# A change to a kernel

A Trainium2 kernel in raw Bass. Each change is traced through the code before it is run; then its result is given, and at the end why.

## The inputs

From the reference program:

~~~python
kernel_name = 'mk_hybrid_d1_jaxref_r8_f259c6'
~~~

The reference program's inputs, by name, type and shape:

~~~text
L0_attn_a_x: float32 [16, 256, 128]
L0_attn_a_head_dim_mask: int32 [128]
L0_attn_a_w_q: float32 [128, 128]
L0_attn_a_w_k: float32 [128, 128]
L0_attn_a_w_v: float32 [128, 128]
L0_attn_a_w_o: float32 [128, 128]
L0_attn_b_attn_W: float32 [128, 384]
L0_attn_b_attn_b: float32 [384]
L0_attn_b_out_W: float32 [128, 128]
L0_attn_b_out_b: float32 [128]
L0_ffn_router_w: float32 [128, 8]
L0_ffn_w1: float32 [8, 128, 512]
L0_ffn_b1: float32 [8, 512]
L0_ffn_w2: float32 [8, 512, 128]
L0_ffn_b2: float32 [8, 128]
L0_ffn_sw1: float32 [128, 512]
L0_ffn_sb1: float32 [512]
L0_ffn_sw2: float32 [512, 128]
L0_ffn_sb2: float32 [128]
~~~

## The kernel

This version passes the check below. Parts that the changes do not touch are left out, as marked.

~~~python
import math
from contextlib import ExitStack
import concourse.bass as bass
from concourse import mybir
ALU = mybir.AluOpType
ACT = mybir.ActivationFunctionType
AX = mybir.AxisListType
F32 = mybir.dt.float32
BF16 = mybir.dt.bfloat16
F32R = mybir.dt.float32r
I32 = mybir.dt.int32
U32 = mybir.dt.uint32
P = 128
SEQS, SEQ, D = 16, 256, 128
T = SEQS * SEQ
NT = T // P
PAIRS = SEQS // 2
E, F = 8, 512
# ... lines 19 to 21 left out
CHUNKS = CAP // P // CH
NCH = E * CHUNKS
PIECES = T // (CH * P)
FRONT = (10, 10)
ITEMS = PIECES + NCH
# ... lines 27 to 40 left out
HEADS, HD = 16, 8
# ... lines 42 to 45 left out
LEAD, SECOND, PLACED = 5, 8, 5
LIMITS, GATES = 7, 14
START = 4
# ... lines 49 to 60 left out
def valid(pair):
    return 0 <= pair < PAIRS
# ... lines 63 to 67 left out
def build(nc, x_in, hd_mask, w_q, w_k, w_v, w_o, attn_W, attn_b, out_W, out_b, router_w,
          w1, b1, w2, b2, sw1, sb1, sw2, sb2, out):
    with ExitStack() as ctx:
        def sb(name, shape, dt=F32):
            return ctx.enter_context(nc.sbuf_tensor(name, shape, dt))
        def sem(name):
            return ctx.enter_context(nc.semaphore(name))
# ... lines 75 to 78 left out
        bank = [ctx.enter_context(nc.psum_tensor(f"bank{k}", [P, 512], F32)) for k in range(8)]
        ident = sb("ident", [P, P])
        before = sb("before", [P, P], BF16)
# ... lines 82 to 95 left out
        bias_rows = sb("bias_rows", [38, P]); bias_T = sb("bias_T", [P, 38])
# ... lines 97 to 146 left out
        S = Signals()
        S.const_pool = sem("const_pool")
        S.const_dve = sem("const_dve")
        S.x_head = sem("x_head")
        S.x_second = sem("x_second")
        S.x_tail = sem("x_tail")
        S.w_in = sem("w_in")
        S.wqkv_in = sem("wqkv_in")
        S.w_moe_in = sem("w_moe_in")
        S.bias_in = sem("bias_in")
        S.bias_tr = sem("bias_tr")
        S.bias_set = sem("bias_set")
        S.w_tr = sem("w_tr")
        S.w_trs = sem("w_trs")
        S.wfold_mm = sem("wfold_mm")
        S.wfold = sem("wfold")
        S.zero_set = sem("zero_set")
        S.slots_zeroed = sem("slots_zeroed")
        S.rows_zeroed = sem("rows_zeroed")
        S.bdk_zeroed = sem("bdk_zeroed")
        S.key_mask = sem("key_mask")
        S.key_mask_in = sem("key_mask_in")
        S.query_mask = sem("query_mask")
        S.query_mask_out = sem("query_mask_out")
        S.ln_stats = sem("ln_stats")
        S.ln_mv = sem("ln_mv")
        S.ln_ve = sem("ln_ve")
        S.ln_rstd = sem("ln_rstd")
        S.xn_ready = sem("xn_ready")
        S.xn_tr = sem("xn_tr")
        S.xnT_ready = sem("xnT_ready")
        S.gv_done = sem("gv_done")
        S.gT_ready = sem("gT_ready")
        S.v_ready = sem("v_ready")
        S.scores_done = sem("scores_done")
        S.max_ready = sem("max_ready")
        S.probs_ready = sem("probs_ready")
        S.probs_tr = sem("probs_tr")
        S.pT_ready = sem("pT_ready")
        S.y_done = sem("y_done")
        S.rsum_ready = sem("rsum_ready")
        S.attn_added = sem("attn_added")
        S.ln2_stats = sem("ln2_stats")
        S.ln2_mv = sem("ln2_mv")
        S.ln2_ve = sem("ln2_ve")
        S.ln2_rstd = sem("ln2_rstd")
        S.ln_nb = sem("ln_nb")
        S.ln2_nb = sem("ln2_nb")
        S.ln_nm = sem("ln_nm")
        S.ln2_nm = sem("ln2_nm")
        S.xn2_ready = sem("xn2_ready")
        S.xn2_tr = sem("xn2_tr")
        S.xn2T_ready = sem("xn2T_ready")
        S.logits_done = sem("logits_done")
        S.lead = sem("lead")
        S.exped = sem("exped")
        S.second = sem("second")
        S.counts_done = sem("counts_done")
        S.placed = sem("placed")
        S.limits = sem("limits")
        S.gated = sem("gated")
        S.slots1 = sem("slots1")
        S.slots2_even = sem("slots2_even")
        S.slots2_odd = sem("slots2_odd")
        S.xg_used = sem("xg_used")
        S.row_set = sem("row_set")
        S.xT_hi = sem("xT_hi")
        S.xT_ready = sem("xT_ready")
        S.w1_hi = sem("w1_hi")
        S.sw1_split = sem("sw1_split")
        S.w1_split = sem("w1_split")
        S.bias_added = sem("bias_added")
        S.h_done = sem("h_done")
        S.h_ready = sem("h_ready")
        S.yo_done = sem("yo_done")
        S.yo_ready = sem("yo_ready")
        S.w1_in0 = sem("w1_in0")
        S.w1_in1 = sem("w1_in1")
        S.y_in0 = sem("y_in0")
        S.y_in1 = sem("y_in1")
        S.comb = sem("comb")
        S.y_used = sem("y_used")
        S.tail_scaled = sem("tail_scaled")
        S.diag_set = sem("diag_set")
        S.tail_mm = sem("tail_mm")
        S.tail_half_dve = sem("tail_half_dve")
        S.tail_dve = sem("tail_dve")
        S.stored = sem("stored")
        S.wb_in = sem("wb_in")
        S.init_b = sem("init_b")
        S.tb_done = sem("tb_done")
        S.tb_ready = sem("tb_ready")
        S.qk_done = sem("qk_done")
        S.qk32_ready = sem("qk32_ready")
        S.vb_done = sem("vb_done")
        S.vb_ready = sem("vb_ready")
        S.hilo_hi = sem("hilo_hi")
        S.hilo_done = sem("hilo_done")
        S.qks_stored0 = sem("qks_stored0")
        S.qks_stored1 = sem("qks_stored1")
        S.bdk_in0 = sem("bdk_in0")
        S.bdk_in1 = sem("bdk_in1")
        S.qc_in0 = sem("qc_in0")
        S.qc_in1 = sem("qc_in1")
        S.a_done = sem("a_done")
        S.amax_done = sem("amax_done")
        S.negT_done = sem("negT_done")
        S.neg_set = sem("neg_set")
        S.c_done = sem("c_done")
        S.exp_done = sem("exp_done")
        S.aff_done = sem("aff_done")
        S.pv_done = sem("pv_done")
        S.ot_ready = sem("ot_ready")
        S.otr_done = sem("otr_done")
        S.osum_ready = sem("osum_ready")
        S.on_ready = sem("on_ready")
        S.onT_done = sem("onT_done")
        S.onT_ready = sem("onT_ready")
        S.pr_done = sem("pr_done")
        S.xb_added = sem("xb_added")
        S.ob_added = sem("ob_added")
        S.v_set = sem("v_set")
# ... lines 269 to 292 left out
        def _(sp):
# ... lines 294 to 314 left out
            def weights(ge):
                h, e = ge % 2, ge % E
                sm = (S.w1_in0, S.w1_in1)[h]
                if ge >= 2:
                    l, last = (ge - 2) // E, CHUNKS * ((ge - 2) % E) + CHUNKS - 1
                    sp.wait_ge(S.yo_done, item_of_chunk(l, last) + 1)
# ... lines 321 to 416 left out
        def _(pool):
# ... lines 418 to 498 left out
            def dispatch(l, k):
                q, c, j = k // 8, k % 8 // 4, k % 4
                n, t = PAIRS * l + q, 4 * q + j
                if k % 4 == 0:
                    if c == 0:
                        pool.wait_ge(S.placed, PLACED * (n + 1))
# ... lines 505 to 527 left out
            def attn_a():
# ... lines 529 to 546 left out
                for i in range(2, PAIRS):
                    n = 2 * i
                    if i > 2:
                        pool.wait_ge(S.probs_tr, n + 1)
                        row()
                        pool.wait_ge(S.gv_done, min(n + 3, SEQS))
# ... lines 553 to 557 left out
                    pool.wait_ge(S.gv_done, min(n + 4, SEQS))
# ... lines 559 to 580 left out
            def causal(t, par, g):
                U = 2 * GRP * t + GRP * par + g
                first = pt[:, g % 2, 0:2, :].rearrange("p u (j q) -> p (u j) q", j=2)[:, :, 0:P]
                second = pt[:, g % 2, 2, :].rearrange("p (j q) -> p j q", j=4)
# ... lines 585 to 632 left out
        def _(pe):
# ... lines 634 to 645 left out
            pe.matmul(bank[2][:, P:2 * P], wT[:, 2, :], wo_m[:, :], start=True, stop=True).then_inc(S.wfold_mm, 1)
            RT_, GV_, KK_, SC_, PT_, Y_, R_ = bank[0], bank[1], bank[2], bank[3:5], bank[5], bank[6], bank[7]
# ... lines 648 to 673 left out
            def a_probs_transpose(n):
                par = n % 2
                pe.wait_ge(S.probs_ready, n + 1)
                need(pe, S.pT_ready, n)
                for kt in range(2):
                    for q in range(2):
                        m = pe.transpose(PT_[:, kt * SEQ + q * P:kt * SEQ + (q + 1) * P], probs[:, par, q, kt * P:(kt + 1) * P], ident[:, :])
                m.then_inc(S.probs_tr, 1)
            def a_values(n):
                par = n % 2
                pe.wait_ge(S.pT_ready, n + 1)
# ... lines 685 to 691 left out
            def r_transpose(n):
                t = 4 * (n % PAIRS)
                pe.wait_ge(S.xn2_ready, n + 1)
                if n == 0:
                    pe.wait_ge(S.bias_set, 1)
                need(pe, S.lead, LEAD * (n - 1) + 2)
                for j in range(4):
                    m = pe.transpose(R_[:, j * P:(j + 1) * P], xr[:, t + j, 0:D], ident[:, :])
                m.then_inc(S.xn2_tr, 1)
            def r_logits(n):
                t = 4 * (n % PAIRS)
                pe.wait_ge(S.xn2T_ready, n + 1)
                for j in range(4):
                    m = pe.matmul(R_[:, j * E:(j + 1) * E], xnT_all[:, (t + j) * P:(t + j + 1) * P], router[:, :], start=True, stop=True)
                m.then_inc(S.logits_done, 1)
            def counts(n, bk):
                q = n % PAIRS
                pe.wait_ge(S.second, SECOND * (n + 1))
                need(pe, S.placed, PLACED * (n - 1) + 1)
                kk, old, new = counted(bk), acc[:, (n + 1) % 2, :], acc[:, n % 2, :]
                mk = MK[:, 4 * q:4 * q + 4, :].unsqueeze(2).broadcast_to([P, 4, 2, 2 * E])
                pe.matmul(kk.rearrange("p t k e -> p t (k e)"), ones_bf[:, :], base_row[:, :].unsqueeze(1).broadcast_to([P, 4, 32]),
                          start=True, stop=False)
                pe.matmul(kk, before[:, :], mk, start=False, stop=False)
                if q > 0:
                    pe.matmul(kk.rearrange("p t k e -> p (t k) e"), ones_bf[:, :], old.unsqueeze(1).broadcast_to([P, 8, 2 * E]),
                              start=False, stop=False)
                pe.matmul(kk[:, :, 1, 0:E], ones_bf[:, :], new[:, E:2 * E].unsqueeze(1).broadcast_to([P, 4, E]), start=False, stop=False)
                for s in range(1, 4):
                    m = pe.matmul(kk[:, s:4], ones_bf[:, :], mk[:, 0:4 - s], start=False, stop=(s == 3))
                if q == PAIRS - 1:
                    m = pe.matmul(bk[:, 384:400], ones_bf[:, :], new, start=True, stop=True)
                m.then_inc(S.counts_done, 1)
            def attn_a_pair(i):
                n = 2 * i
                if valid(i):
# ... lines 728 to 733 stand in the diff
                    a_values(n)
                if 0 <= n + 3 < SEQS:
                    a_transpose(n + 3)
                if valid(i - 2):
                    counts(i - 2, KK_)
                if valid(i):
                    a_probs_transpose(n + 1)
                if 0 <= n + 2 < SEQS:
# ... lines 742 to 747 stand in the diff
                    r_logits(i - 1)
                if valid(i):
# ... lines 750 to 760 stand in the diff
                if piece_of(l, w) is not None:
                    wt = sw1_hl
                    pe.wait_ge(S.sw1_split, 2)
                else:
                    ge, c = E * l + (w - FRONT[l]) // CHUNKS, w - FRONT[l]
# ... lines 766 to 771 left out
                if w < 2 and l == 0:
                    if w == 0:
                        pe.wait_ge(S.gT_ready, SEQS)
                        pe.wait_ge(S.v_ready, SEQS)
                    else:
                        pe.wait_ge(S.placed, PLACED * (PAIRS - 3) + 1)
                        pe.wait_ge(S.probs_ready, SEQS - 1)
                if w < 2 and l == 1:
                    pe.wait_ge((S.amax_done, S.exp_done)[w], 3 * GRP * SEQS)
# ... lines 781 to 786 left out
            def second_mm(l, w):
                n = ITEMS * l + w
                if piece_of(l, w) is not None:
                    wt = sw2_s
                    pe.wait_ge(S.w_moe_in, 16 * 4)
                else:
                    wt = w2_s[(E * l + (w - FRONT[l]) // CHUNKS) % 2]
                pe.wait_ge(S.h_ready, n + 1)
                need(pe, S.yo_ready, n - 1)
                if w == 0:
                    pe.wait_ge((S.probs_ready, S.ot_ready)[l], SEQS)
                elif w == 1:
                    pe.wait_ge((S.attn_added, S.xb_added)[l], SEQS)
                elif w == 4:
                    pe.wait_ge(S.lead, LEAD * (PAIRS * (l + 1) - 1) + 2)
                for j in range(CH):
                    for f in range(FT):
                        m = pe.matmul(yb(w, l)[:, j * P:(j + 1) * P], hT[:, w % 2, f, j * P:(j + 1) * P], wt[:, f, :],
# ... lines 805 to 824 stand in the diff
                if k == 0:
                    if g == 0:
                        pe.wait_ge((S.qc_in0, S.qc_in1)[par], 64 * t + 64)
                        pe.wait_ge((S.bdk_in0, S.bdk_in1)[par], 16 * 12 * (t + 1))
# ... lines 829 to 841 left out
            def neg_transpose(t, par, g):
# ... lines 843 to 845 left out
                pe.transpose(MB[:, 0:P], negp[:, g % 2, :], ident[:, :]).then_inc(S.negT_done, 1)
# ... lines 847 to 922 left out
            def attn_b_pair(i):
                for h in range(2):
                    for g in range(GRP):
# ... lines 926 to 928 left out
                        if valid(g1[0]):
                            if g == 3 and h == 0 and valid(i - 3):
                                pe.wait_ge(S.placed, PLACED * (PAIRS + i - 3) + 1)
# ... lines 932 to 950 left out
                        if g == 2:
# ... lines 952 to 955 left out
                            if valid(i - 2) and h == 0:
                                r_transpose(PAIRS + i - 2)
                            if valid(i - 2) and h == 1:
                                r_logits(PAIRS + i - 2)
                            if valid(i - 3) and h == 0:
                                pe.wait_ge(S.neg_set, min(2 * GRP * i + g, GRP * SEQS))
                                counts(PAIRS + i - 3, MB)
                        if i == -1 and h == 0 and g == 2:
                            first_mm(0, ITEMS - 1)
                            pe.wait_ge(S.vb_ready, 1)
                            second_mm(0, ITEMS - 2)
                            pe.wait_ge(S.qk32_ready, 1)
                            second_mm(0, ITEMS - 1)
                            pe.wait_ge(S.yo_ready, ITEMS)
                        t, par, gg = shifted_group(i, h, g, -GRP)
                        if g == 3 and valid(t):
                            if valid(i - 2):
                                if h == 0:
                                    pe.wait_ge(S.xn2T_ready, PAIRS + i - 1)
                                else:
                                    pe.wait_ge(S.lead, LEAD * (PAIRS + i - 2) + 2)
                            o_back(t, par)
            def attn_b_end():
# ... lines 979 to 990 left out
                r_transpose(n - 1)
                counts(n - 2, MB)
# ... lines 993 to 996 left out
                r_logits(n - 1)
# ... lines 998 to 1000 left out
                first_mm(1, 0)
                first_mm(1, 1)
                second_mm(1, 0)
                counts(n - 1, MB)
                pe.wait_ge(S.on_ready, SEQS)
                r_transpose(n)
                first_mm(1, 2)
                r_logits(n)
                second_mm(1, 1)
# ... lines 1010 to 1016 stand in the diff
            for i in range(-1, PAIRS):
                attn_b_pair(i)
            attn_b_end()
            moe(1, START, ITEMS)
            second_mm(1, ITEMS - 1)
            pe.wait_ge(S.diag_set, 16)
            pe.wait_ge(S.limits, LIMITS * LAYERS)
            pe.wait_ge(S.xT_ready, ITEMS * LAYERS)
            pe.wait_ge(S.h_ready, ITEMS * LAYERS - 1)
# ... lines 1026 to 1034 left out
        def _(act):
# ... lines 1036 to 1039 left out
            act.dma_start(router[:, :], router_w).then_inc(S.bias_in, 16)
            act.dma_start(bias_rows[0:E * FT, :], b1.rearrange("e (f p) -> (e f) p", p=P)).then_inc(S.bias_in, 16)
            act.dma_start(bias_rows[E * FT:E * FT + FT, :], sb1.rearrange("(f p) -> f p", p=P)).then_inc(S.bias_in, 16)
            qkv_b = attn_b.rearrange("(h c d) -> c h d", c=3, d=8)
            act.dma_start(bias_rows[36:37, :], qkv_b[0:1].rearrange("c h d -> c h d")).then_inc(S.bias_in, 16)
            act.dma_start(bias_rows[37:38, :], qkv_b[1:2].rearrange("c h d -> c h d")).then_inc(S.bias_in, 16)
            act.wait_ge(S.wfold_mm, 1)
            act.activation(m_qk[:, :], bank[2][:, 0:P], ACT.Copy, scale=float(D) ** -0.5)
            act.activation(m_vo[:, :], bank[2][:, P:2 * P], ACT.Copy).then_inc(S.wfold, 1)
            RT_, GV_, SC_, PT_, R_ = bank[0], bank[1], bank[3:5], bank[5], bank[7]
            def xnT_copy(n):
# ... lines 1051 to 1053 left out
                act.activation(xnT[:, n % 2, :], RT_[:, 0:SEQ], ACT.Copy).then_inc(S.xnT_ready, 1)
            def v_copy(n):
                need(act, S.y_done, n - 1)
                act.activation(v_s[:, n % 2, :, :].rearrange("p a d -> p (a d)"), GV_[:, SEQ:2 * SEQ], ACT.Copy).then_inc(S.v_ready, 1)
# ... lines 1058 to 1065 left out
            def g_copy(n):
                act.wait_ge(S.gv_done, n + 1)
                need(act, S.scores_done, n)
                act.activation(gT[:, :], GV_[:, 0:SEQ], ACT.Copy).then_inc(S.gT_ready, 1)
            def p_copy(n):
                act.wait_ge(S.probs_tr, n + 1)
                need(act, S.y_done, n)
                act.activation(pT[:, :, :].rearrange("p a k -> p (a k)"), PT_[:, :], ACT.Copy).then_inc(S.pT_ready, 1)
            def r_copy(n):
                act.wait_ge(S.xn2_tr, n + 1)
                t = 4 * (n % PAIRS)
                act.activation(xnT_all[:, t * P:(t + 4) * P], R_[:, :], ACT.Copy).then_inc(S.xn2T_ready, 1)
            def gate_exps(n):
                q = n % PAIRS
                act.wait_ge(S.lead, LEAD * n + 2)
                act.activation(G[:, 4 * q:4 * q + 4, :], S_[:, :, :], ACT.Exp).then_inc(S.exped, 1)
            def attn_a_pair(i):
                n = 2 * i
                if valid(i):
                    p_copy(n)
                if 0 <= n + 2 < SEQS:
                    g_copy(n + 2)
                if 0 <= n + 1 < SEQS:
                    exps(n + 1)
                if 0 <= n + 2 < SEQS:
                    v_copy(n + 2)
                if 0 <= n + 3 < SEQS:
                    xnT_copy(n + 3)
                if valid(i):
# ... lines 1095 to 1100 stand in the diff
                    exps(n + 2)
                if valid(i - 1):
                    gate_exps(i - 1)
                if 0 <= n + 3 < SEQS:
# ... lines 1105 to 1116 stand in the diff
                b0 = E * FT if p is not None else FT * ((w - FRONT[l]) // CHUNKS)
                act.wait_ge(S.h_done, n + 1)
                need(act, S.yo_done, n - 1)
                for f in range(FT):
# ... lines 1121 to 1126 stand in the diff
                act.wait_ge(S.slots2_odd, 256 * (l + 1))
                if l == 0:
                    act.wait_ge(S.slots_zeroed, 16)
                    act.wait_ge(S.rows_zeroed, 16)
                by_block = x_slots[0:CH * P, :].rearrange("(i r) d -> r i d", r=BLK)
                g = NCH * l
# ... lines 1133 to 1147 stand in the diff
                            diagonal(k)
                    if l == 1 and w in TAIL_SCALE:
                        for q in TAIL_SCALE[w]:
                            scale_tail(q)
            def diagonal(k):
                t = 4 * BY_PE + k // 2
                act.wait_ge(S.gated, GATES * LAYERS)
                act.activation(diag(k), ident[:, :], ACT.Copy, scale=gate[:, k % 2, t:t + 1]).then_inc(S.diag_set, 1)
            def scale_tail(q):
                act.wait_ge(y_back[q], 32)
                act.wait_ge(S.gated, GATES * LAYERS)
                for t in range(4 * q, 4 * q + 4):
                    a = act.activation(y_all[:, 1, t, :], y_all[:, 1, t, :], ACT.Copy, scale=gate[:, 1, t:t + 1])
                a.then_inc(S.tail_scaled, 1)
            AB, CB, OB, MB, XB, ZB = bank[0:2], bank[2:4], bank[4], bank[5], bank[6], bank[7]
            def o_copy(t, par):
# ... lines 1164 to 1166 left out
                act.activation(oT[:, 0:2, :].rearrange("p g t -> p (g t)"), OB[:, :], ACT.Copy).then_inc(S.ot_ready, 1)
            def on_copy(t, par):
# ... lines 1169 to 1171 left out
                act.activation(onT[:, :], XB[:, 0:SEQ], ACT.Copy).then_inc(S.onT_ready, 1)
            def first_rows():
                rows = qk_rows[0].rearrange("(g r) a b t -> r g a b t", g=GRP)
                act.wait_ge(S.qks_stored0, 16)
                for k in range(BY_SP, 12):
                    part, j = divmod(k, 4)
                    act.dma_start(bdk[32 * part + HD * j:32 * part + HD * j + HD, 0, :, j, :].bitcast(F32),
                                  rows[HD * j:HD * j + HD, :, part % 2, 1, :]).then_inc(S.bdk_in0, 16)
                for part in range(3):
                    act.dma_start(qc[32 * part:32 * part + 32, 0, :, :].bitcast(F32), rows[:, :, part // 2, 0, :]).then_inc(S.qc_in0, 16)
            def bt_copy(t, par):
# ... lines 1183 to 1185 left out
                act.activation(xnT[:, par, :], ZB[:, 0:SEQ], ACT.Copy).then_inc(S.tb_ready, 1)
            def qk_bias(t, par):
# ... lines 1188 to 1190 left out
                act.activation(qk32[:, 0, :], XB[:, 0:SEQ], ACT.Identity, bias=bq_s[:, 0:1], scale=HD ** -0.5)
                act.activation(qk32[:, 1, :], XB[:, SEQ:2 * SEQ], ACT.Identity, bias=bias_T[:, 37:38]).then_inc(S.qk32_ready, 1)
            def neg_copy(t, par, g):
                U = 2 * GRP * t + GRP * par + g
                act.wait_ge(S.negT_done, U + 1)
                act.activation(qc[96:P, par, g, 0:P], MB[96:P, 0:P], ACT.Copy)
                act.activation(qc[96:P, par, g, P:SEQ], MB[64:96, 0:P], ACT.Copy).then_inc(S.neg_set, 1)
# ... lines 1198 to 1211 left out
            def norms_b(q):
                act.wait_ge(S.ln_nb, q)
                act.wait_ge(S.tb_done, 2 * q)
                for j in range(4):
                    a = act.activation(xn[:, j, :], x[:, 4 * q + j, :], ACT.Identity, bias=nb[:, j:j + 1],
                                       scale=rstd[:, 4 * q + j:4 * q + j + 1])
                a.then_inc(S.xn_ready, 1)
            def norms_r(q):
# ... lines 1220 to 1224 left out
                for j in range(4):
                    a = act.activation(xr[:, 4 * q + j, 0:D], x[:, 4 * q + j, :], ACT.Identity, bias=nb2[:, j:j + 1],
                                       scale=rstd2[:, j:j + 1])
                a.then_inc(S.xn2_ready, 1)
            def attn_b_pair(i):
                for h in range(2):
                    for g in range(GRP):
# ... lines 1232 to 1241 left out
                        if i == -1 and h == 0 and g == 2:
                            silus(0, ITEMS - 1)
                            first_rows()
                        if g == 3 and h == 0 and valid(i - 2):
                            r_copy(PAIRS + i - 2)
# ... lines 1247 to 1254 left out
                        if g == 3 and h == 1 and valid(i - 2):
                            gate_exps(PAIRS + i - 2)
# ... lines 1257 to 1261 left out
            def attn_b_end():
# ... lines 1263 to 1267 left out
                r_copy(n - 1)
                o_copy(t, 1)
                gate_exps(n - 1)
                on_copy(t, 1)
                silus(1, 0)
                silus(1, 1)
                r_copy(n)
# ... lines 1275 to 1281 stand in the diff
            attn_b_end()
            moe(1, START, ITEMS)
        @block.vector
        def _(dve):
            dve.memset(mask_f[:, :], 0.0).then_inc(S.const_dve, 1)
            dve.memset(xg_all[:, :], 0.0).then_inc(S.zero_set, 1)
            SC_, Y_, R_ = bank[3:5], bank[6], bank[7]
# ... lines 1289 to 1316 left out
            def norm_r(n, j):
                t = 4 * (n % PAIRS) + j
                if j == 0:
                    if n == PAIRS:
                        dve.wait_ge(S.slots1, 512)
                        dve.wait_ge(S.slots2_even, 256)
                        dve.wait_ge(S.slots2_odd, 256)
                    dve.wait_ge(S.ln2_rstd, n + 1)
                a = dve.tensor_scalar(xr[:, t, 0:D], x[:, t, :], mv2[:, j, 0:1], rstd2[:, j:j + 1], ALU.subtract, ALU.mult)
                if j == 3:
                    a.then_inc(S.xn2_ready, 1)
# ... lines 1328 to 1330 left out
            logits = R_[:, 0:4 * E].rearrange("p (t e) -> p t e", t=4)
            def lead(n, k):
                q, done = n % PAIRS, LEAD * n + k
                if k == 0:
                    dve.wait_ge(S.logits_done, n + 1)
                    dve.tensor_reduce(r1[:, :], logits, AX.X, ALU.max).then_inc(S.lead, 1)
                    return
                dve.wait_ge(S.lead, done)
                if k == 1:
                    need(dve, S.exped, n)
                    dve.tensor_tensor(S_[:, :, :], logits, over_e(r1[:, :]), ALU.subtract).then_inc(S.lead, 1)
                elif k == 2:
                    dve.scalar_tensor_tensor(out=t1[:, :, :], in0=S_[:, :, :], scalar=0.0, in1=rev_b, op0=ALU.is_ge, op1=ALU.mult
                                             ).then_inc(S.lead, 1)
                elif k == 3:
                    dve.tensor_reduce(r2[:, :], t1[:, :, :], AX.X, ALU.max).then_inc(S.lead, 1)
                else:
                    dve.tensor_tensor(MK[:, 4 * q:4 * q + 4, E:2 * E], t1[:, :, :], over_e(r2[:, :]), ALU.is_equal).then_inc(S.lead, 1)
            def second(n, k):
                q, done = n % PAIRS, SECOND * n + k
                mk = MK[:, 4 * q:4 * q + 4, :]
                if k == 0:
                    dve.wait_ge(S.exped, n + 1)
                    dve.wait_ge(S.lead, LEAD * (n + 1))
                    dve.scalar_tensor_tensor(out=t2[:, :, :], in0=mk[:, :, E:2 * E], scalar=0.5, in1=G[:, 4 * q:4 * q + 4, :],
                                             op0=ALU.is_lt, op1=ALU.mult).then_inc(S.second, 1)
                    return
                dve.wait_ge(S.second, done)
                if k == 1:
                    dve.tensor_reduce(r3[:, :], t2[:, :, :], AX.X, ALU.max).then_inc(S.second, 1)
                elif k == 2:
                    dve.tensor_tensor(t3[:, :, :], t2[:, :, :], over_e(r3[:, :]), ALU.is_equal).then_inc(S.second, 1)
                elif k == 3:
                    dve.tensor_tensor(t3[:, :, :], t3[:, :, :], rev_b, ALU.mult).then_inc(S.second, 1)
                elif k == 4:
                    dve.tensor_reduce(r4[:, :], t3[:, :, :], AX.X, ALU.max).then_inc(S.second, 1)
                elif k == 5:
                    dve.tensor_tensor(mk[:, :, 0:E], t3[:, :, :], over_e(r4[:, :]), ALU.is_equal).then_inc(S.second, 1)
                elif k == 6:
                    dve.tensor_reduce(cnt[:, :], mk.rearrange("p t e -> p e t"), AX.X, ALU.add).then_inc(S.second, 1)
                else:
                    need(dve, S.counts_done, n)
                    new, old = acc[:, n % 2, :], acc[:, (n + 1) % 2, :]
                    if q == 0:
                        dve.tensor_copy(new, cnt[:, :]).then_inc(S.second, 1)
                    else:
                        dve.tensor_tensor(new, old, cnt[:, :], ALU.add).then_inc(S.second, 1)
            def placed(n, k, bk):
                q, done = n % PAIRS, PLACED * n + k
                rr = RR[:, 4 * q:4 * q + 4, :]
                if k == 0:
                    dve.wait_ge(S.counts_done, n + 1)
                    mk = MK[:, 4 * q:4 * q + 4, :].unsqueeze(2).broadcast_to([P, 4, 2, 2 * E])
                    dve.tensor_tensor(sel[:, :, :, :], mk, counted(bk), ALU.mult).then_inc(S.placed, 1)
                    return
                dve.wait_ge(S.placed, min(done, PLACED * n + 3))
                if k == 1:
                    dve.tensor_reduce(rr.rearrange("p t r -> p (t r)"), sel[:, :, :, :].rearrange("p t k (c e) -> p (t k c) e", c=2),
                                      AX.X, ALU.add).then_inc(S.placed, 1)
                elif k == 2:
                    dve.tensor_scalar(far[:, :, :], rr[:, :, 2:4], float(CAP), FAR, ALU.is_ge, ALU.mult).then_inc(S.placed, 1)
                elif k == 3:
                    dve.scalar_tensor_tensor(out=slot_u[:, 0, 4 * q:4 * q + 4], in0=rr[:, :, 0], scalar=-1.0, in1=far[:, :, 0],
                                             op0=ALU.mult, op1=ALU.add).then_inc(S.placed, 1)
                else:
                    dve.tensor_tensor(slot_u[:, 1, 4 * q:4 * q + 4], rr[:, :, 1], far[:, :, 1], ALU.add).then_inc(S.placed, 1)
# ... lines 1397 to 1424 left out
            def gates(l, k):
# ... lines 1426 to 1445 left out
                elif k == 7:
                    dve.scalar_tensor_tensor(out=gk[:, 0, :], in0=RR[:, :, 3], scalar=float(CAP), in1=gk[:, 0, :], op0=ALU.is_lt, op1=ALU.mult)
                    a = dve.scalar_tensor_tensor(out=es[:, :], in0=RR[:, :, 0], scalar=-1.0, in1=es[:, :], op0=ALU.mult, op1=ALU.is_ge)
                elif k == 8:
                    a = dve.tensor_tensor(gk[:, 1, :], gk[:, 1, :], es[:, :], ALU.mult)
                elif k == 9:
                    a = dve.tensor_tensor(gk[:, :, :], gk[:, :, :], zs[:, :].unsqueeze(1).broadcast_to([P, 2, NT]), ALU.mult)
                elif k == 10:
                    a = dve.tensor_tensor(den[:, :], gk[:, 0, :], gk[:, 1, :], ALU.add)
                elif k == 11:
                    a = dve.tensor_scalar(den[:, :], den[:, :], TINY, None, ALU.max)
                elif k == 12:
# ... lines 1458 to 1461 left out
            def maxes(n):
                par = n % 2
                dve.wait_ge(S.scores_done, n + 1)
                dve.tensor_reduce(negmax[:, par, :], SC_[par][:, :].rearrange("p (q k) -> p q k", q=2), AX.X, ALU.max,
                                  negate=True).then_inc(S.max_ready, 1)
# ... lines 1467 to 1469 left out
            def add_attn(n):
                dve.wait_ge(S.y_done, n + 1)
                dve.wait_ge(S.rsum_ready, n + 1)
                for q in range(2):
                    xs = x[:, 2 * n + q, :]
                    a = dve.scalar_tensor_tensor(out=xs, in0=Y_[:, q * P:(q + 1) * P], scalar=rsum[:, n % 2, q:q + 1], in1=xs,
                                                 op0=ALU.mult, op1=ALU.add)
                a.then_inc(S.attn_added, 1)
            def split_sw1():
                dve.wait_ge(S.w_moe_in, 16 * 4)
                dve.tensor_copy(sw1_hl[:, 0, :], sw1_s[:, :]).then_inc(S.sw1_split, 1)
                dve.wait_ge(S.sw1_split, 1)
                dve.tensor_tensor(sw1_hl[:, 1, :], sw1_s[:, :], sw1_hl[:, 0, :].bitcast(F32), ALU.subtract).then_inc(S.sw1_split, 1)
            def x_split(l, w):
                n, p = ITEMS * l + w, piece_of(l, w)
                need(dve, S.h_done, n - 1)
                if p is not None:
                    dve.wait_ge(S.xn2T_ready, PAIRS * l + p // 2 + 1)
                    src = xnT_all[:, CH * P * p:CH * P * (p + 1)]
                else:
                    c = w - FRONT[l]
                    g = NCH * l + c
                    dve.wait_ge(gat[g % RING], 16 * CHUNK_LOADS * (g // RING + 1))
                    dve.transpose(x_cols[:, c % 2, :], xg[:, g % RING, :, :].rearrange("p i e -> p (i e)")).then_inc(S.xg_used, 1)
                    dve.wait_ge(S.xg_used, g + 1)
                    src = x_cols[:, c % 2, :]
                dve.tensor_copy(xT_hl[:, w % 2, 0, :], src).then_inc(S.xT_hi, 1)
                dve.wait_ge(S.xT_hi, n + 1)
                dve.tensor_tensor(xT_hl[:, w % 2, 1, :], src, xT_hl[:, w % 2, 0, :].bitcast(F32), ALU.subtract).then_inc(S.xT_ready, 1)
            def attn_a_pair(i):
                n = 2 * i
# ... lines 1501 to 1515 stand in the diff
                    dve.wait_ge((S.x_head, S.x_second)[i + 2], 16)
                    stats(i + 2, i + 3)
                if i == -1:
                    dve.wait_ge(S.xn_tr, 2)
# ... lines 1520 to 1525 left out
                if 0 <= n + 2 < SEQS:
                    maxes(n + 2)
# ... lines 1528 to 1531 left out
                for j in range(LEAD):
                    if led:
                        lead(i - 1, j)
                    if valid(i + 2) and i >= 0 and j < 4:
                        if j == 0:
                            need(dve, S.xn_tr, 2 * i + 4)
# ... lines 1538 to 1570 stand in the diff
                    dve.tensor_copy(wT[:, :, :].rearrange("p a d -> p (a d)"), bank[1][:, 0:3 * P]).then_inc(S.w_trs, 1)
                    dve.wait_ge(S.w_in, 16 * 2)
                    dve.tensor_copy(mask_f[:, :], mask_i[:, :]).then_inc(S.const_dve, 1)
                    dve.wait_ge(S.const_dve, 2)
                    dve.tensor_scalar(wo_m[:, :], wo[:, :], mask_f[:, 0:1], None, ALU.mult).then_inc(S.w_trs, 1)
                    for j in range(4):
                        norm(0, 1, j)
                attn_a_pair(i)
            def bias_add(l, q):
                xs = x[:, 4 * q:4 * q + 4, :]
                dve.scalar_tensor_tensor(out=xs, in0=sb2_b[:, :].unsqueeze(1).broadcast_to([P, 4, D]),
                                         scalar=SHARED_SCALE, in1=xs, op0=ALU.mult, op1=ALU.add).then_inc(S.bias_added, 1)
            def w1_split(ge):
                h = ge % 2
                dve.wait_ge((S.w1_in0, S.w1_in1)[h], 32 * (ge // 2 + 1))
                if ge >= 2:
                    l, last = (ge - 2) // E, CHUNKS * ((ge - 2) % E) + CHUNKS - 1
                    dve.wait_ge(S.h_done, item_of_chunk(l, last) + 1)
# ... lines 1589 to 1600 left out
            def y_copy(l, w):
                n, p = ITEMS * l + w, piece_of(l, w)
                rows = yb(w, l)[:, 0:CH * P].rearrange("p (a d) -> p a d", a=CH)
                dve.wait_ge(S.yo_done, n + 1)
                if p is not None:
                    dve.wait_ge(S.bias_added, PAIRS * l + p // 2 + 1)
                    xs = x[:, CH * p:CH * p + CH, :]
                    dve.scalar_tensor_tensor(out=xs, in0=rows, scalar=SHARED_SCALE, in1=xs, op0=ALU.mult, op1=ALU.add
                                             ).then_inc(S.yo_ready, 1)
                    return
                c = w - FRONT[l]
                g = NCH * l + c
                need(dve, sca[g % RING], 32 * (g // RING))
                e = c // CHUNKS
# ... lines 1615 to 1643 stand in the diff
                    if l == 0 and w == ITEMS - 3:
                        combine(0, 0)
                        combine(0, 1)
                        stats_b(0)
                    if c % CHUNKS == 3 and 0 <= c < NCH - CHUNKS:
                        w1_split(E * l + c // CHUNKS + 1)
                    if w > 0 and c != -1:
                        y_copy(l, w - 1)
                    if l == 1 and w == ITEMS - 2:
                        tail_add(0)
                        tail_half(2)
                    if l == 1 and w == ITEMS - 1:
# ... lines 1656 to 1660 left out
                    if w < FRONT[l] and w % 2 == 0:
                        bias_add(l, w // 2)
# ... lines 1663 to 1665 left out
                    elif w == (5, 6)[l]:
                        w1_split(E * l)
                    if c in (21, 26, 31) and 5 + (c - 21) // 5 >= (FRONT[l] + 1) // 2:
                        bias_add(l, 5 + (c - 21) // 5)
                    if 5 <= c < 5 + GATES:
                        gates(l, c - 5)
                    if l == 0 and w == ITEMS - 2:
# ... lines 1673 to 1681 left out
            def tail_add(q):
# ... lines 1683 to 1687 left out
                else:
                    dve.wait_ge(S.yo_ready, ITEMS * LAYERS)
# ... lines 1690 to 1730 left out
            def divide(t, par):
# ... lines 1732 to 1735 left out
                dve.reciprocal(osum[:, :, :].rearrange("p q h -> p (q h)"), o[:, :, HD]).then_inc(S.osum_ready, 1)
# ... lines 1737 to 1753 left out
            def attn_b_pair(i):
                for h in range(2):
                    for g in range(GRP):
# ... lines 1757 to 1760 left out
                        if again and g < 2:
                            second(PAIRS + i - 3, 4 * g)
                        if again and g == 3:
                            placed(PAIRS + i - 3, 1, MB)
# ... lines 1765 to 1770 left out
                        if first:
                            lead(PAIRS + i - 2, 0)
                        if valid(i):
                            max_b(i, h, g, 1)
                        if again and g < 2:
                            second(PAIRS + i - 3, 4 * g + 1)
                        if again and g == 3:
                            placed(PAIRS + i - 3, 2, MB)
                        if first:
                            lead(PAIRS + i - 2, 1)
                        if valid(i):
                            max_b(i, h, g, 2)
                        if again and g < 2:
                            second(PAIRS + i - 3, 4 * g + 2)
                        if again and g == 3:
                            placed(PAIRS + i - 3, 3, MB)
                            placed(PAIRS + i - 3, 4, MB)
                        if first:
                            lead(PAIRS + i - 2, 2)
                        if h == 0 and g in (1, 3) and valid(i + 2):
                            combine(i + 2, g // 2)
                        if again and g < 2:
                            second(PAIRS + i - 3, 4 * g + 3)
# ... lines 1794 to 1797 left out
                        if i == -1 and h == 0 and g == 2:
                            y_copy(0, ITEMS - 2)
                            y_copy(0, ITEMS - 1)
                        if again and g == 2:
                            placed(PAIRS + i - 3, 0, MB)
                        if g == 3 and h == 1 and valid(i - 1):
                            dve.wait_ge(S.xb_added, 2 * i)
                            stats2(i - 1, 0)
                            stats2(i - 1, 1)
                        if first:
                            lead(PAIRS + i - 2, 3)
# ... lines 1809 to 1814 stand in the diff
                    second(n - 2, k)
                divide(t, 0)
                for k in range(3, SECOND):
                    second(n - 2, k)
                for j in range(4):
                    norm_r(n - 1, j)
                x_split(1, 0)
                add_out(t, 0)
                for k in range(PLACED):
                    placed(n - 2, k, MB)
                divide(t, 1)
                for k in range(LEAD):
                    lead(n - 1, k)
                x_split(1, 1)
                add_out(t, 1)
                dve.wait_ge(S.xb_added, SEQS)
# ... lines 1831 to 1833 left out
                for k in range(SECOND):
                    second(n - 1, k)
                for j in range(4):
                    norm_r(n, j)
                x_split(1, 2)
                for k in range(PLACED):
                    placed(n - 1, k, MB)
                bias_add(1, 0)
                y_copy(1, 0)
                for k in range(LEAD):
                    lead(n, k)
                x_split(1, 3)
                for k in range(SECOND):
                    second(n, k)
                bias_add(1, 1)
                y_copy(1, 1)
                x_split(1, 4)
# ... lines 1851 to 1857 stand in the diff
                attn_b_pair(i)
            attn_b_end()
            moe(1, START, ITEMS)
            tail_half(5)
            tail_add(4)
            y_copy(1, ITEMS - 1)
# ... lines 1864 to 1868 left out
def kernel(**inputs):
# ... lines 1870 to 1878 left out
    out = nc.dram_tensor("out_x", (SEQS, SEQ, D), F32, kind="ExternalOutput").ap()
# ... lines 1880 to 1882 left out
~~~

## The check

Each version is built for the chip and then run in the instruction-level simulator with its race detector on. The run must end, and the outputs must be finite and agree with the reference within bounds. A version can fail by a data race, a semaphore race, a deadlock, NaN or inf, wrong values, a read of memory that it has not written, or a refusal by the build. The simulator fills memory that was never written with NaN and refuses most reads of bytes that still belong to an earlier tile. The race detector takes semaphore waits and drains, with what follows from them, as order. Queue order serves between TensorE's matmuls and transposes, except in the row-tile case below; on another engine it does not order a compute instruction's write after an earlier compute instruction's read, whatever the distance. It also counts as data races, when nothing orders them, two engines on one PSUM bank and 32-partition quadrant, reads included; two matmuls from different row tiles of one tiling mode into one bank and quadrant; and two Pool instructions in which different Q7 cores both read or both write the same 16 partitions, the cores being counted from each operand's start partition. A wait on an engine's compute instruction covers its earlier compute instructions. Most reads of SBUF or PSUM bytes last written under another tensor's name are refused, padding included.

## Change 1, to the kernel above

~~~diff
--- before.py
+++ after.py
@@ -728,6 +728,8 @@
                     a_probs_transpose(n)
                 if 0 <= n + 1 < SEQS:
                     a_scores(n + 1)
+                if i == PAIRS - 1:
+                    first_mm(0, 0)
                 if 0 <= n + 2 < SEQS:
                     a_project(n + 2)
                 if valid(i):
@@ -742,6 +744,8 @@
                     a_scores(n + 2)
                 if valid(i - 1):
                     r_transpose(i - 1)
+                if i == PAIRS - 1:
+                    first_mm(0, 1)
                 if 0 <= n + 3 < SEQS:
                     a_project(n + 3)
                 if valid(i - 1):
@@ -750,11 +754,6 @@
                     a_values(n + 1)
                 if 0 <= n + 4 < SEQS:
                     a_transpose(n + 4)
-            for i in range(-2, PAIRS):
-                attn_a_pair(i)
-                if i == -1:
-                    pe.wait_ge(S.bias_in, 16 * 5)
-                    pe.transpose(R_[:, 0:38], bias_rows[:, :], ident[0:38, 0:38]).then_inc(S.bias_tr, 1)
             HB = bank[0:4]
             def first_mm(l, w):
                 n = ITEMS * l + w
@@ -805,20 +804,27 @@
                                       start=(f == 0), stop=(f == FT - 1))
                 m.then_inc(S.yo_done, 1)
             def moe(l, start, upto):
-                last = PAIRS * (l + 1) - 1
                 for w in range(start, upto):
-                    c = w - FRONT[l]
                     first_mm(l, w)
-                    if l == 0 and w == 1:
-                        r_logits(last)
                     if w > 0:
                         second_mm(l, w - 1)
-                    if l == 0 and w == 0:
-                        pe.wait_ge(S.pT_ready, SEQS)
-                        counts(last - 1, bank[5])
-                        r_transpose(last)
-                    elif l == 0 and w == 2:
-                        counts(last, bank[5])
+            def attn_a_end():
+                last = PAIRS - 1
+                second_mm(0, 0)
+                first_mm(0, 2)
+                pe.wait_ge(S.pT_ready, SEQS)
+                counts(last - 1, bank[5])
+                r_transpose(last)
+                second_mm(0, 1)
+                r_logits(last)
+                first_mm(0, 3)
+                second_mm(0, 2)
+                counts(last, bank[5])
+            for i in range(-2, PAIRS):
+                attn_a_pair(i)
+                if i == -1:
+                    pe.wait_ge(S.bias_in, 16 * 5)
+                    pe.transpose(R_[:, 0:38], bias_rows[:, :], ident[0:38, 0:38]).then_inc(S.bias_tr, 1)
             AB, CB, OB, MB, XB, ZB = bank[0:2], bank[2:4], bank[4], bank[5], bank[6], bank[7]
             def pass1(t, par, g, k):
                 U = 2 * GRP * t + GRP * par + g
@@ -1010,7 +1016,8 @@
                 first_mm(1, 3)
                 second_mm(1, 2)
                 counts(n, MB)
-            moe(0, 0, ITEMS - 1)
+            attn_a_end()
+            moe(0, START, ITEMS - 1)
             keep_busy(8)
             pe.wait_ge(S.yo_ready, ITEMS - 2)
             pe.wait_ge(S.init_b, 1)
@@ -1095,6 +1102,8 @@
                     p_copy(n + 1)
                 if valid(i - 1):
                     r_copy(i - 1)
+                if i == PAIRS - 1:
+                    silus(0, 0)
                 if 0 <= n + 3 < SEQS:
                     g_copy(n + 3)
                 if 0 <= n + 2 < SEQS:
@@ -1105,12 +1114,6 @@
                     v_copy(n + 3)
                 if 0 <= n + 4 < SEQS:
                     xnT_copy(n + 4)
-            for i in range(-2, PAIRS):
-                attn_a_pair(i)
-                if i == -1:
-                    act.wait_ge(S.bias_tr, 1)
-                    act.activation(bias_T[:, :], R_[:, 0:38], ACT.Copy).then_inc(S.bias_set, 1)
-            act.activation(bq_s[:, :], bias_T[:, 36:37], ACT.Copy, scale=HD ** -0.5)
             HB = bank[0:4]
             def silus(l, w):
                 n, p = ITEMS * l + w, piece_of(l, w)
@@ -1121,6 +1124,12 @@
                     a = act.activation(hT[:, w % 2, f, :], HB[2 * (w % 2) + f // 2][:, (f % 2) * 256:(f % 2) * 256 + 256],
                                        ACT.Silu, bias=bias_T[:, b0 + f:b0 + f + 1])
                 a.then_inc(S.h_ready, 1)
+            for i in range(-2, PAIRS):
+                attn_a_pair(i)
+                if i == -1:
+                    act.wait_ge(S.bias_tr, 1)
+                    act.activation(bias_T[:, :], R_[:, 0:38], ACT.Copy).then_inc(S.bias_set, 1)
+            act.activation(bq_s[:, :], bias_T[:, 36:37], ACT.Copy, scale=HD ** -0.5)
             def first_chunk(l):
                 act.wait_ge(S.slots1, 512 * (l + 1))
                 act.wait_ge(S.slots2_even, 256 * (l + 1))
@@ -1133,15 +1142,10 @@
                 for b in range(BY_SP_FIRST, D // BLK):
                     act.dma_start(xg[BLK * b:BLK * b + BLK, g % RING, :, :], by_block[:, :, BLK * b:BLK * b + BLK]).then_inc(gat[g % RING], 16)
             def moe(l, start, upto):
-                last = PAIRS * (l + 1) - 1
                 for w in range(start, upto):
                     if w == FRONT[l]:
                         first_chunk(l)
                     silus(l, w)
-                    if l == 0 and w == 0:
-                        r_copy(last)
-                    elif l == 0 and w == 1:
-                        gate_exps(last)
                     c = w - FRONT[l] - 24
                     if l == 1 and 0 <= c < 8:
                         for k in range(2 * c, 2 * c + 2):
@@ -1275,7 +1279,12 @@
                 gate_exps(n)
                 silus(1, 2)
                 silus(1, 3)
-            moe(0, 0, ITEMS - 1)
+            silus(0, 1)
+            r_copy(PAIRS - 1)
+            silus(0, 2)
+            gate_exps(PAIRS - 1)
+            silus(0, 3)
+            moe(0, START, ITEMS - 1)
             act.wait_ge(S.init_b, 1)
             for i in range(-1, PAIRS):
                 attn_b_pair(i)
@@ -1501,15 +1510,17 @@
                 routed, led = valid(i - 2), valid(i - 1)
                 if valid(i):
                     inverse_sums(n)
-                if 0 <= n + 1 < SEQS:
-                    maxes(n + 1)
                 if valid(i):
                     add_attn(n)
-                for j in range(PLACED):
+                if routed:
+                    placed(i - 2, 0, bank[2])
+                for j in range(1, PLACED):
                     if routed:
                         placed(i - 2, j, bank[2])
-                    if led and j < 4:
-                        norm_r(i - 1, j)
+                    if led:
+                        norm_r(i - 1, j - 1)
+                if i == PAIRS - 1:
+                    x_split(0, 1)
                 if i == 0:
                     stats(4, 5)
                 if i < 0:
@@ -1538,33 +1549,30 @@
                         norm(i + 2, i + 3, j)
                 if i == -1:
                     stats(3, 4)
+                if valid(i):
+                    add_attn(n + 1)
                 if led:
                     second(i - 1, 0)
-                    second(i - 1, 1)
                 if valid(i):
                     stats2(i, 0)
                 if led:
-                    second(i - 1, 2)
-                    second(i - 1, 3)
-                if i == PAIRS - 2:
-                    split_sw1()
-                if i == PAIRS - 1:
-                    x_split(0, 0)
-                    x_split(0, 1)
-                if valid(i):
-                    add_attn(n + 1)
-                if led:
-                    second(i - 1, 4)
+                    second(i - 1, 1)
                 if valid(i):
                     dve.wait_ge(S.attn_added, n + 2)
                     stats2(i, 1)
                 if led:
-                    second(i - 1, 5)
+                    second(i - 1, 2)
+                if 0 <= n + 3 < SEQS:
+                    maxes(n + 3)
                 if valid(i):
                     stats2_end(i)
-                if led:
-                    second(i - 1, 6)
-                    second(i - 1, 7)
+                for j in range(3, SECOND):
+                    if led:
+                        second(i - 1, j)
+                if i == PAIRS - 3:
+                    split_sw1()
+                if i == PAIRS - 2:
+                    x_split(0, 0)
             for i in range(-2, PAIRS):
                 if i == -1:
                     dve.wait_ge(S.w_tr, 1)
@@ -1615,29 +1623,14 @@
                 dve.tensor_tensor(yo[:, g % RING, :, :], rows, b2_b[:, e:e + 1, :].broadcast_to([P, CH, D]), ALU.add
                                   ).then_inc(S.yo_ready, 1)
             def moe(l, start, upto):
-                last = PAIRS * (l + 1) - 1
                 for w in range(start, upto):
                     c = w - FRONT[l]
-                    if l == 0 and w == 0:
-                        for j in range(4):
-                            norm_r(last, j)
                     if c == -1:
                         y_copy(l, w - 1)
-                    if w + 1 < ITEMS and not (l == 0 and w == 0):
+                    if w + 1 < ITEMS:
                         x_split(l, w + 1)
                         if 0 <= c + 1 < NCH:
                             rows_of(l, c + 1)
-                    if l == 0 and w == 1:
-                        for k in range(PLACED):
-                            placed(last - 1, k, bank[5])
-                        for k in range(LEAD):
-                            lead(last, k)
-                    elif l == 0 and w == 2:
-                        for k in range(SECOND):
-                            second(last, k)
-                    elif l == 0 and w == 3:
-                        for k in range(PLACED):
-                            placed(last, k, bank[5])
                     if l == 1 and w == ITEMS - 2:
                         tail_half(0)
                         tail_half(1)
@@ -1809,6 +1802,26 @@
                             lead(PAIRS + i - 2, 4)
                         if g == 3 and h == 1 and valid(i - 1):
                             stats2_end(PAIRS + i - 1)
+            def attn_a_end():
+                last = PAIRS - 1
+                for j in range(4):
+                    norm_r(last, j)
+                x_split(0, 2)
+                for k in range(PLACED):
+                    placed(last - 1, k, bank[5])
+                bias_add(0, 0)
+                y_copy(0, 0)
+                for k in range(LEAD):
+                    lead(last, k)
+                x_split(0, 3)
+                for k in range(SECOND):
+                    second(last, k)
+                y_copy(0, 1)
+                bias_add(0, 1)
+                x_split(0, 4)
+                for k in range(PLACED):
+                    placed(last, k, bank[5])
+                y_copy(0, 2)
             def attn_b_end():
                 t, n = PAIRS - 1, 2 * PAIRS - 1
                 for k in range(3):
@@ -1851,7 +1864,8 @@
                 for k in range(PLACED):
                     placed(n, k, MB)
                 y_copy(1, 2)
-            moe(0, 0, ITEMS - 1)
+            attn_a_end()
+            moe(0, START, ITEMS - 1)
             dve.wait_ge(S.wb_in, 16 * WB_LOADS)
             dve.wait_ge(S.init_b, 1)
             for i in range(-1, PAIRS):
~~~

### Trace

1. Hunks in order.
 - PE `attn_a_pair`: at i=7, `first_mm(0, 0)` follows `a_scores(15)` and `first_mm(0, 1)` follows `r_transpose(6)` (banks 0-3, `h_done`).
 - PE loop: moved below the definitions.
 - PE `moe`/`attn_a_end`: items 0-3 of layer 0 unrolled with `counts(6)`, `counts(7)` on bank 5 and `r_transpose(7)`, `r_logits(7)` on bank 7. `moe(0, START, ...)` begins at 4.
 - ACT: `silus(0, 0)` in pair 7; loop moved; `silus(0, 1..3)`, `r_copy(7)`, `gate_exps(7)` unrolled.
 - DVE `attn_a_pair`: `maxes(n + 1)` becomes `maxes(n + 3)` one pair earlier; `norm_r` shifts one `placed` step; `add_attn(n + 1)` moves up; `second` respaced; `split_sw1` at i=5, `x_split(0, 0)` at i=6, `x_split(0, 1)` at i=7.
 - DVE `moe`/`attn_a_end`: the layer-0 specials unrolled.

2. Coverage of `maxes`. Pair -1 (n=-2) issues `maxes(0)` and `maxes(1)`; pair 0 issues 2 and 3; pair 6 (n=12) issues 14 and 15; pair 7 issues none. `max_ready` therefore still counts 1 to 16 in order.

3. Does `maxes(n + 3)` block DVE on something that needs DVE later? It waits `scores_done` n+4, from `a_scores(n + 3)` in PE pair i+1, behind `a_probs_transpose(n + 2)`. That needs `probs_ready` n+3, from `exps(n + 2)` in ACT pair i, which needs `maxes(n + 2)`, earlier in the same DVE pair. PE pair i also holds `counts(i - 2)`, needing `second` 8(i-1), finished in DVE pair i-1. Its `r_transpose(i - 1)` needs `norm_r(i - 1)`, issued earlier in pair i; `r_logits(i - 1)` follows from ACT. `gate_exps(i - 1)` needs `lead`, also earlier. Only `stats2_end(i)`, the rest of `second(i - 1)` and, near the end, splits follow, and none feeds `a_scores(n + 3)`. For i=6, `a_scores(15)` stands before `first_mm(0, 0)`, so the `x_split(0, 0)` after `maxes(15)` is not awaited first. No cycle.

4. Pair -1: `maxes(1)` waits for `a_scores(1)` in PE pair 0. PE passes the bias transpose first, which needs only DMA loads in `bias_in`. The `stats(3, 4)` of pair -1 stands before `maxes(1)`. The norms for `a_transpose(2)` are in left-out lines 1520-1525, above `maxes(n + 2)`, or in unseen code; the printed order shows no loop.

5. `negmax[:, 1]` is rewritten by `maxes(n + 3)` after `exps(n + 1)` read it. The wait is still `scores_done`, on a scores matmul that reuses the same SC bank; the body of `a_scores` is left out, but that chain has the same endpoints as before and the move does not shorten it.

6. `add_attn(n + 1)` earlier: it waits `y_done` n+2 from `a_values(n + 1)`. This needs `p_copy(n + 1)`, `exps(n + 1)` and `maxes(n + 1)`, the last now in pair i-1. None depends on `second(i - 1)`. `stats2(i, 1)` keeps its `attn_added` n+2 wait. The sums for n+1 come from unprinted lines 1520-1525, above the new site.

7. `norm_r`: j runs 1 to 4, so `j - 1` gives 0 to 3, all four tiles. Its reads of `mv2` precede the write in `stats2_end(i)`; `lead` waits on DVE's own later increments lie between and cover them. The `t2`, `r3`, `cnt` reuse in `second` is likewise behind own-semaphore waits, `second(n, 0)` waiting `LEAD * (n + 1)`.

8. `first_mm(0, 0)`: do banks 0 and 1 still hold live attention data? `gT_ready` 16 means `g_copy(15)`, and `v_ready` 16 means `v_copy(15)`, both in ACT pair 6; `xnT_copy(15)` feeds that projection and lies before. In PE pair 7 `a_project` and `a_transpose` have indices 16 and above, so nothing writes banks 0 or 1 afterwards. `v_copy(15)` needs `y_done` 14, from `a_values(13)` in PE pair 6. `xT_ready` 1 comes from DVE pair 6, `sw1_split` 2 from pair 5. Reachable and ordered.

9. `first_mm(0, 1)`: banks 2 and 3. `counts(5, KK_)` wrote bank 2 just earlier on PE; the wait `PLACED * 5 + 1 = 26` is exactly `placed(5, 0)`, its DVE reader. `probs_ready` 15 is `exps(14)`, the last reader of bank 3; scores 15 sit in bank 4. `x_split(0, 1)` in DVE pair 7 follows `placed(5)` and `norm_r(6)`, which need `counts(5)` and `a_values(14)`, both before `first_mm(0, 1)` on PE. `need(h_done, 0)` is nothing. The bank question ends at those two waits.

10. `silus(0, 0)` waits `h_done` 1, posted well before; its `bias_T` write is behind `bias_set`, which PE awaited in `r_transpose(0)`, so `h_done` carries it. `gate_exps(6)` after it needs `lead(6)`, from `r_logits(6)`, which needs `r_copy(6)` placed before the silus. Sound.

11. `attn_a_end` by hand.
 - PE `second_mm(0, 0)`: `h_ready` 1, `probs_ready` 16.
 - `first_mm(0, 2)`: `xT_ready` 3 from `x_split(0, 2)`, whose `h_done` need is 1.
 - `counts(6, bank[5])`: `pT_ready` 16 frees bank 5, `second` 56 comes from pair 7.
 - `r_transpose(7)`: `xn2_ready` 8 from `norm_r(7)`, `lead` 32.
 - `second_mm(0, 1)`: `h_ready` 2 from `silus(0, 1)`, `attn_added` 16.
 - `r_logits(7)`: `r_copy(7)` after `silus(0, 1)`.
 - DVE `placed(6)`, `bias_add(0, 0)`, `y_copy(0, 0)` (`yo_done` 1), `lead(7)`, `x_split(0, 3)` (`h_done` 2), then `second(7)`, needing `gate_exps(7)` after `silus(0, 2)`, whose `h_done` 3 is posted.
 - PE `first_mm(0, 3)`, `second_mm(0, 2)` with `yo_ready` 1, and `counts(7)` with `second` 64 and `placed` 31.
 - DVE `y_copy(0, 1)`, `bias_add(0, 1)`, `x_split(0, 4)` (`h_done` 3), `placed(7)`, `y_copy(0, 2)` with `bias_added` 2.
 Each wait is met by an earlier item.

12. Hand-over at w=4: PE `first_mm(0, 4)`, `second_mm(0, 3)`; ACT `silus(0, 4)`; DVE `x_split(0, 5)`, `y_copy(0, 3)`, `bias_add(0, 2)`. No item is doubled or skipped. Left-out lines 1656-1660 and 1663-1665 could hold something for w below 4; the printed lines show none.

13. Names: `HB`, `first_mm`, `silus`, `x_split` are all defined before the moved loops run; DVE `attn_a_end` is called after `y_copy` and `bias_add`. No new tensors or operands appear.

14. The riskiest new access is `first_mm(0, 1)` writing banks 2 and 3 inside pair 7, closed by `PLACED * (PAIRS - 3) + 1` and `probs_ready` 15. The riskiest wait is `maxes(n + 3)`, closed by step 3. The forecast is a pass, with remaining doubt in unprinted bodies.

Verdict before the run: it passes the check (chance of passing: 82 in 100).

### Result

The version passed the check. It also gave the right result on a Trainium2 chip.

## Why change 1 passed

A near version deadlocked:

~~~text
DeadlockException: Deadlock detected!
simulate(): machine quiescent with 14 timeline(s) still parked — deadlock:
  Core 0: PE waits for DVE, DVE waits for PE.
  Core 0: PE is stuck at I-2772 (EventSemaphore, just before kernel.py:783): xT_ready (Sem166) is 1 and must be >= 2. DVE I-11050 (TensorTensor, kernel.py:1507) would add 1, but comes 28 instructions after I-11005, where DVE is stuck; 110 more instructions would add to it.
  Core 0: DVE is stuck at I-11005 (TensorReduce, kernel.py:1345): logits_done (Sem152) is 6 and m
~~~

From that version to this one:

~~~diff
--- before.py
+++ after.py
@@ -1520,4 +1520,6 @@
                     if led:
                         norm_r(i - 1, j - 1)
+                if i == PAIRS - 1:
+                    x_split(0, 1)
                 if i == 0:
                     stats(4, 5)
@@ -1572,6 +1574,4 @@
                 if i == PAIRS - 2:
                     x_split(0, 0)
-                if i == PAIRS - 1:
-                    x_split(0, 1)
             for i in range(-2, PAIRS):
                 if i == -1:
~~~

The easiest place to break is pair i=7, between PE and DVE. PE issues `r_transpose(i - 1)`, then the new `first_mm(0, 1)`, and only then `r_logits(i - 1)`. In program order, the logits of route 6 therefore sit behind a matmul that needs `xT_ready` 2.

That count comes from `x_split(0, 1)`. DVE issues it after the `placed`/`norm_r` loop and before the loop holding `lead(i - 1, j)`, whose first trip waits `dve.wait_ge(S.logits_done, n + 1)`, here 7. What stands ahead of the split on DVE needs `add_attn(14)`'s `a_values(14)` and `placed(5, 0)`'s `counts(5, KK_)`. PE issues both before `first_mm(0, 1)`, so the chain ends.

The near version had the same call at the end of the pair, after `lead(6)` and `second(6)`. Its message shows the cycle: PE stuck with `xT_ready` 1 where 2 is needed, and DVE stuck in a TensorReduce with `logits_done` 6. That is `lead(6, 0)`; the needed 7 follows from the code, as the message is cut off. The TensorTensor that would add to `xT_ready` is named 28 instructions later.

The deciding rule comes from code and message: each engine's stream stops at an unmet wait, so the producer must precede any wait depending on the blocked consumer.

The trace in hindsight. The forecast was right. Step 9 came nearest: it placed `x_split(0, 1)` after `placed(5)` and `norm_r(6)` and took what they need to be before `first_mm(0, 1)` on PE. That placing holds in the near version too, so it does not tell the two apart. No step states that `r_logits(6)` follows `first_mm(0, 1)` while `lead(6, 0)` follows the split.

Step 9 is false in "`norm_r(6)`, which need `counts(5)` and `a_values(14)`": `norm_r(6)` reads tiles 24 to 27, sequences 12 and 13, so its attention input ends at `a_values(13)`. The need for `a_values(14)` comes from `add_attn(14)`, earlier in the DVE pair.

Steps 4, 5, 6 and 12 rested partly on left-out lines (norms, `a_scores`, the sums, the `moe` body); the passing check settles those doubts for this version.

To carry over. When a matmul is moved between a transpose and the logits of a routing step, check that the other engine issues the matmul's operand producer before its own wait on those logits.
